# A change to a kernel

A Trainium2 kernel in raw Bass. Each change is traced through the code before it is run; then its result is given, and at the end why.

## The inputs

The reference program's inputs, by name, type and shape:

~~~text
L0_attn_a_x: float32 [32, 256, 128]
L0_attn_a_W_qkv: float32 [384, 128]
L0_attn_a_proj: float32 [16, 8, 128]
L0_attn_a_W_out: float32 [128, 128]
L0_attn_a_b_out: float32 [128]
L0_attn_b_wq: float32 [128, 128]
L0_attn_b_wk: float32 [128, 128]
L0_attn_b_wv: float32 [128, 256]
L0_attn_b_wg: float32 [128, 256]
L0_attn_b_wo: float32 [256, 128]
L0_ffn_wg_red: float32 [16, 128]
L0_ffn_wg: float32 [8, 16]
L0_ffn_w1: float32 [8, 128, 512]
L0_ffn_b1: float32 [8, 512]
L0_ffn_w2: float32 [8, 512, 128]
L0_ffn_b2: float32 [8, 128]
~~~

## The kernel

This version passes the check below. Parts that the changes do not touch are left out, as marked.

~~~python
from contextlib import ExitStack, contextmanager
import numpy as np
import concourse.bass as bass
from concourse import mybir
F32 = mybir.dt.float32
BF16 = mybir.dt.bfloat16
I32 = mybir.dt.int32
ALU = mybir.AluOpType
ACT = mybir.ActivationFunctionType
AX = mybir.AxisListType.X
ds = bass.ds
P = 128
NB = 32
TPB = 2
NT = NB * TPB
D = 128
EPS = 1e-5
H, HD, F = 16, 8, 128
KVW = HD + 1
CT = 32
U = 16
E, HID, GD = 8, 512, 16
HC = HID // P
HT = NT // 2
# ... lines 25 to 30 left out
RH, KD, VD = 8, 16, 256
# ... lines 32 to 56 left out
def known(b):
    return isinstance(b, int)
def build(nc, ap, out):
# ... lines 60 to 64 left out
    with ctx:
        bank = [ctx.enter_context(nc.psum_tensor(f"bank{i}", [P, 512], F32)) for i in range(8)]
# ... lines 67 to 70 left out
        buf = dict(
            bank=bank, xs=xs, xn_all=xn_all, ident=ident, next_stats=next_stats,
            xn=sb("xn", [P, TPB, D]), xnT=sb("xnT", [P, TPB * P]),
            stats=sb("stats", [P, TPB, 6]), both=sb("both", [P, TPB, 2]),
            diff=sb("diff", [P, TPB]), sq=sb("sq", [P, TPB]), mean=sb("mean", [P, TPB]), quarter=sb("quarter", [P, HT]),
            var=sb("var", [P, TPB]), rstd=sb("rstd", [P, TPB]), mhalf=sb("mhalf", [P, HT]),
# ... lines 77 to 89 left out
        with ExitStack() as c:
            shapes = dict(w4=[P, 4, D], wv=[P, VD], wgate=[P, VD], wo=[P, 2, D], tab=[P, 4, 256], tri=[P, P], quads=[P, 4],
                          octs=[P, RH])
            const = {n: c.enter_context(nc.sbuf_tensor(n, shape, F32)) for n, shape in shapes.items()}
# ... lines 94 to 102 left out
    bank = buf["bank"]
# ... lines 104 to 150 left out
            nc.tensor.matmul(bank[1][:, 0:E], wgr[:], wgT[:], start=True, stop=True).then_inc(pe_g, 1)
def stats_for_experts(nc, buf, b):
# ... lines 153 to 160 stand in the diff
        nc, buf = self.nc, self.buf
# ... lines 162 to 181 stand in the diff
        if not known(b) or b > 0:
# ... lines 183 to 195 stand in the diff
        last.then_inc(self.done, 1)
def load_bulk(sp, ap, buf, moe, bulk, part):
# ... lines 198 to 203 left out
    if part == 2:
        sp.dma_start(moe["U128"][:], ap["before"]).then_inc(bulk["w"], 16)
        sp.dma_start(moe["w2s"][:], ap["w2"]).then_inc(bulk["w"], 16)
        sp.dma_start(moe["b2bc"][:], ap["b2"].to_broadcast([P, E * D])).then_inc(bulk["w"], 16)
# ... lines 208 to 211 left out
def linear_attention(nc, ap, buf, moe, bulk, sem):
    bank, ident, xs = buf["bank"], buf["ident"], buf["xs"]
    RING, KV_BANK, AT_BANK, BT_BANK, MISC = bank[0:4], bank[4], bank[5], bank[6], bank[7]
    v_ps = AT_BANK[:, 0:TPB * D].rearrange("p (t h c) -> p t h c", t=TPB, h=H)
# ... lines 216 to 222 stand in the diff
        "xnT_ps", "xnT_sb", "qk_ps", "qk_sb", "rest", "mid", "lo"))
    stored, stacked = [S("stored0"), S("stored1")], [S("stacked0"), S("stacked1")]
    v_done, v_sb, feat, neg_act, neg_dve, expd, phi = (S(n) for n in (
        "v_ps", "v_sb", "feature", "neg_act", "neg_dve", "exp", "phi"))
    kv_done, kvT_sb, kvb_done, kv_sb, at_done, at_sb, bt_done, an_step, an_done = (S(n) for n in (
        "kv_ps", "kvT_sb", "kvb_ps", "kv_sb", "at_ps", "at_sb", "bt_ps", "an_step", "an"))
    anT_ps, anT_sb, y_done, biased, x_added = (S(n) for n in ("anT_ps", "anT_sb", "y_ps", "biased", "x_added"))
    bounce = nc.dram_tensor("a_bounce", (2, P, 3, 2, 256), BF16).ap()
    p_bounce = nc.dram_tensor("a_proj_bounce", (P, 3, F), BF16).ap()
    with ExitStack() as c:
# ... lines 233 to 237 left out
        qk, rest = sb("qk", [P, 2, 256]), sb("rest", [P, 2, 256])
        parts = sb("parts", [P, 3, 2, 256], BF16)
# ... lines 240 to 243 left out
        kphi, qphi = sb("kphi", [P, 8, 512]), sb("qphi", [P, 8, 512])
        kvS = sb("kvS", [P, H, CT])
        atS = sb("atS", [P, 2, 512])
        den, rec = sb("den", [P, TPB, H // 2]), sb("rec", [P, TPB, H // 2])
        an, anT = sb("an", [P, TPB, D]), sb("anT", [P, TPB * P])
# ... lines 249 to 257 left out
        def known(b):
            return isinstance(b, int)
        def holds(b, more):
            return not known(b) or b + more < NB
# ... lines 262 to 296 left out
        def _(pool):
            nc.gpsimd.memset(pstk[:], 0.0).then_inc(p_zero, 1)
# ... lines 299 to 307 stand in the diff
                pool.wait_ge(ln.done, b + 1)
                nc.gpsimd.tensor_tensor(xs[:, ds(2 * b, 2), :], xs[:, ds(2 * b, 2), :],
# ... lines 310 to 317 stand in the diff
            pool.wait_ge(ld, 64)
            ln.root(pool, 0)
            ln.scale_on_pool(pool, 0, xnT_ps)
# ... lines 321 to 327 stand in the diff
            def norm_transposes(b):
                pe.wait_ge(ln.done, b + 1)
                if not known(b) or b >= 1:
                    pe.wait_ge(qk_sb, 2 * b)
                if not known(b) or b >= 4:
                    pe.wait_ge(x_added, b - 3)
                for t in range(TPB):
                    last = nc.tensor.transpose(MISC[:, t * P:(t + 1) * P], buf["xn"][:, t, :], ident[:])
                last.then_inc(xnT_ps, 1)
# ... lines 337 to 348 left out
            def feature(b, p, s):
# ... lines 350 to 353 left out
                for j in range(2):
                    dst = RING[s % 4][:, j * 256:(j + 1) * 256]
# ... lines 356 to 375 left out
            def kv_transposes(b):
                pe.wait_ge(kvT_sb, b + 1)
                if not known(b) or b > 0:
                    pe.wait_ge(an_done, 2 * b)
# ... lines 380 to 396 stand in the diff
                if half:
                    pe.wait_ge(an_done, 2 * b + 1)
                for t in range(TPB):
                    for g in range(2):
                        last = nc.tensor.transpose(BT_BANK[:, (2 * t + g) * P:(2 * t + g + 1) * P],
                                                   atS[:, half, g * 256 + t * P:g * 256 + (t + 1) * P], ident[:])
                last.then_inc(bt_done, 1)
            def an_transposes(b):
                pe.wait_ge(an_done, 2 * b + 2)
                pe.wait_ge(qk_sb, 2 * (b + 4) if holds(b, 3) else 2 * NB)
# ... lines 407 to 409 left out
            def project(b):
                pe.wait_ge(anT_sb, b + 1)
                for t in range(TPB):
                    last = nc.tensor.matmul(y_ps[:, t, :], anT[:, t * P:(t + 1) * P], wout[:], start=True, stop=True)
                last.then_inc(y_done, 1)
            def body(b, p):
# ... lines 416 to 431 stand in the diff
                        back_transposes(b - 1, 1)
                    if s == 11 and before:
                        an_transposes(b - 1)
                    if s == 12 and holds(b, 2):
                        values(b + 2)
                    if s == 13:
# ... lines 438 to 445 stand in the diff
                norm_transposes(b)
                queries_keys(b, 0)
                queries_keys(b, 1)
                if b:
                    pe.wait_ge(v_sb, b)
                values(b)
# ... lines 452 to 462 stand in the diff
        @block.scalar
        def _(act):
            def copy_xnT(b):
# ... lines 466 to 468 left out
                nc.scalar.copy(buf["xnT"][:], MISC[:, 0:256]).then_inc(xnT_sb, 1)
            def copy_qk(b, p):
# ... lines 471 to 473 left out
                nc.scalar.copy(qk[:], MISC[:].rearrange("p (s n) -> p s n", s=2)).then_inc(qk_sb, 1)
            def high(b, p):
# ... lines 476 to 484 stand in the diff
                    act.wait_ge(kv_done, 4 * (b - 1))
                nc.scalar.copy(v32[:, p, :, :, 0:HD], v_ps).then_inc(v_sb, 1)
            def copy_kvT(b):
# ... lines 488 to 494 stand in the diff
                nc.scalar.copy(anT[:], MISC[:, 0:256]).then_inc(anT_sb, 1)
            def negative(b, s):
                act.wait_ge(feat, U * b + s + 1)
                nc.scalar.activation(neg[:, s % 4, :], RING[s % 4][:], ACT.Relu, scale=-1.0).then_inc(neg_act, 1)
            def exponential(b, s):
                if s % 2 == 0 or s == 9:
                    act.wait_ge(neg_act, (U // 2 + 1) * b + s // 2 + (2 if s >= 9 else 1))
                else:
                    act.wait_ge(neg_dve, (U // 2 - 1) * b + s // 2 + (0 if s > 9 else 1))
                nc.scalar.activation(ex[:, s % 4, :], neg[:, s % 4, :], ACT.Exp,
                                     scale=-1.0 if s % 2 == 0 or s == 9 else 1.0).then_inc(expd, 1)
            def body(b, p):
                before = not known(b) or b > 0
                for s in range(U):
# ... lines 509 to 514 left out
                    if s == 1 and holds(b, 2):
                        copy_xnT(b + 2)
                    if s == 3 and before:
                        copy_at(b - 1, 0)
                    if s == 4 and holds(b, 2):
                        copy_qk(b + 2, p)
                    if s == 5 and holds(b, 2):
# ... lines 522 to 529 stand in the diff
                        copy_kvT(b)
                    if s == 13 and holds(b, 2):
# ... lines 532 to 534 left out
            nc.scalar.copy(p_parts[:, 0], proj[:]).then_inc(p_split, 1)
            act.wait_ge(p_split, 2)
            nc.scalar.copy(p_parts[:, 1], p_rest[:]).then_inc(p_split, 1)
            for b in range(2):
# ... lines 539 to 545 stand in the diff
            exponential(b, U - 1)
# ... lines 547 to 550 left out
        def _(dve):
            def xn(t):
                return buf["xn"][:, t, :]
            def normalised(b):
                if not known(b) or b > 0:
                    dve.wait_ge(xnT_ps, b)
                ln.scale(dve, b, xn)
            def negative(b, s):
                dve.wait_ge(feat, U * b + s + 1)
                nc.vector.tensor_scalar_min(neg[:, s % 4, :], RING[s % 4][:], 0.0).then_inc(neg_dve, 1)
            def features(b, s):
                dve.wait_ge(expd, U * b + s + 1)
                if s < 8:
                    if not known(b) or b > 0:
                        dve.wait_ge(kv_done, 4 * b - 4 + s // 2 + 1)
                    dst = kphi[:, s, :]
# ... lines 567 to 591 stand in the diff
                nc.vector.tensor_tensor(xs[:, ds(2 * b, 2), :], y_ps, xs[:, ds(2 * b, 2), :],
                                        ALU.add).then_inc(x_added, 1)
            def body(b, p):
                before = not known(b) or b > 0
                for s in range(U):
# ... lines 597 to 600 left out
                    elif before:
                        features(b - 1, U - 2 + s)
                    if s == 6 and before:
                        normalise(b - 1, 0)
# ... lines 605 to 611 stand in the diff
                    if s == 13:
                        copy_kv(b)
                    if s == 15 and (not known(b) or b >= 2):
                        dve.wait_ge(x_added, b - 1)
# ... lines 616 to 621 stand in the diff
            dve.wait_ge(init, 1)
            dve.wait_ge(p_split, 1)
            nc.vector.tensor_tensor(p_rest[:], proj[:], p_parts[:, 0], ALU.subtract).then_inc(p_split, 1)
# ... lines 625 to 631 stand in the diff
            features(b, U - 2)
            features(b, U - 1)
            normalise(b, 0)
            normalise(b, 1)
            add(b)
            dve.wait_ge(x_added, NB)
            for b in (NB - 2, NB - 1):
# ... lines 639 to 646 left out
def expert_layer(nc, ap, buf, moe, sem, tag, const=None, out=None):
    back = NT if out is not None else HT
    bank, ident, xs, xn_all = buf["bank"], buf["ident"], buf["xs"], buf["xn_all"]
    S = lambda n: sem(f"{tag}_{n}")
    stat, power, normed = S("ln_stat"), S("ln_power"), S("normed")
    xnT_ps, xnT_sb, kept, lg_ps = S("xnT_ps"), S("xnT_sb"), S("kept"), S("logit_ps")
# ... lines 653 to 655 left out
    wl, xl, st = [S(f"ld_w{p}") for p in range(4)], [S(f"ld_x{p}") for p in range(4)], [S(f"st_y{p}") for p in range(4)]
    gat = [S(f"gather{i}") for i in range(8)]
    xT_ps, xT_sb, h_ps, h_sb, y_ps_done, y_sb = (S(n) for n in ("xT_ps", "xT_sb", "h_ps", "h_sb", "y_ps", "y_sb"))
    x_added, out_st, const_ld = S("x_added"), S("store_out"), S("ld_next")
    with ExitStack() as c:
        def sb(name, shape, dt=F32):
            return c.enter_context(nc.sbuf_tensor(f"{tag}_{name}", shape, dt))
        stats, both = buf["next_stats"], sb("both", [P, NT, 2])
        diff, sq, mean, var, rstd = (sb(n, [P, NT]) for n in ("diff", "sq", "mean", "var", "rstd"))
# ... lines 665 to 985 left out
def retention(nc, ap, buf, moe, const, sem):
    bank, ident, xs = buf["bank"], buf["ident"], buf["xs"]
    T_BANK, Q_BANK, VG_BANK = bank[0], bank[1], bank[2]
    S_BANK, D_BANK, O_BANK, OB_BANK = bank[3:5], bank[5], bank[6], bank[7]
    S = lambda n: sem(f"r_{n}")
    ln = Norm(nc, buf, sem, "r")
    fetched = [S(f"fetched{i}") for i in range(4)]
    xnT_ps, xnT_sb, a_ps, b_ps, v_ps, g_ps, v_sb, g_sb = (S(n) for n in (
        "xnT_ps", "xnT_sb", "a_ps", "b_ps", "v_ps", "g_ps", "v_sb", "g_sb"))
    turned, rotated, summed, prod_done, hi_done, rest_done, mid_done, lo_done = (S(n) for n in (
# ... lines 996 to 999 left out
    oT_sb, sq_sb, o_back, small_ps, small_step, ms_sb, root, gf_done, gated = (S(n) for n in (
        "oT_sb", "sq_sb", "o_back", "small_ps", "small_step", "ms_sb", "root", "gf", "gated"))
    gT_ps, gT_sb, y_ps, x_added = (S(n) for n in ("gT_ps", "gT_sb", "y_ps", "x_added"))
    bounce = nc.dram_tensor("r_bounce", (2, P, 3, 2, 256), BF16).ap()
    with ExitStack() as c:
        def sb(name, shape, dt=F32):
            return c.enter_context(nc.sbuf_tensor("r_" + name, shape, dt))
        w4, wv, wg, wo, tab, tri, quads, pairs = (const[n] for n in (
            "w4", "wv", "wgate", "wo", "tab", "tri", "quads", "octs"))
        xnT = sb("xnT", [P, 2, 256])
        r1, r2 = sb("r1", [P, 2, 256]), sb("r2", [P, 2, 256])
        qk, rest = sb("qk", [P, 2, 256]), sb("rest", [P, 2, 256])
        kcum, prod = sb("kcum", [P, 256]), sb("prod", [P, 2, 256])
        parts = sb("parts", [P, 3, 2, 256], BF16)
        stk = sb("stk", [NTERM * KD, 2, 2, RH, 256], BF16)
        v32, gate = sb("v32", [P, 2, TPB, RH, RHD]), sb("gate", [P, 2, TPB * RH, RHD])
        sT = sb("sT", [P, RH, SC])
        oTs, oSq = sb("oTs", [P, 512]), sb("oSq", [P, 512])
# ... lines 1018 to 1024 stand in the diff
            for b in range(FETCH_ROUNDS):
                body(b, b % 2)
            with eng.Fori(FETCH_ROUNDS // 2, NB // 2 - 2) as i:
                body(2 * i, 0)
                body(2 * i + 1, 1)
            for b in range(NB - 4, NB):
                body(b, b % 2)
        def known(b):
            return isinstance(b, int)
        def holds(b, more):
            return not known(b) or b + more < NB
        def after(b, n=0):
            return not known(b) or b > n
# ... lines 1038 to 1055 left out
        def _(pool):
            def rest_of(b):
                pool.wait_ge(hi_done, b + 1)
                nc.gpsimd.tensor_tensor(rest[:], qk[:], parts[:, 0], ALU.subtract).then_inc(rest_done, 1)
# ... lines 1060 to 1064 left out
            def low(b):
                pool.wait_ge(mid_done, b + 1)
                nc.gpsimd.tensor_tensor(parts[:, 2], rest[:], parts[:, 1], ALU.subtract).then_inc(lo_done, 1)
            def head_gates(b, p):
                pool.wait_ge(ms_sb, b + 1)
                nc.gpsimd.tensor_tensor(fac[:], ms[:], buf["mhalf"][:, 0:TPB * RH], ALU.pow).then_inc(root, 1)
                pool.wait_ge(root, b + 1)
                pool.wait_ge(g_sb, b + 1)
                if after(b):
                    pool.wait_ge(gated, b)
                nc.gpsimd.tensor_tensor(gf[:], gate[:, p], fac[:, :, None].to_broadcast([P, TPB * RH, RHD]),
                                        ALU.mult).then_inc(gf_done, 1)
            def fetch(first, count):
# ... lines 1078 to 1091 stand in the diff
            for b in range(2):
                ln.root(pool, b + 1)
                rest_of(b)
# ... lines 1095 to 1098 left out
            head_gates(NB - 1, 1)
        @block.tensor
        def _(pe):
            def norm_transposes(b, p):
# ... lines 1103 to 1111 stand in the diff
                    last = nc.tensor.transpose(T_BANK[:, t * P:(t + 1) * P], buf["xn"][:, t, :], ident[:])
                last.then_inc(xnT_ps, 1)
            def project(b, p, half):
                if half == 0:
                    pe.wait_ge(xnT_sb, b + 1)
                if half or after(b):
                    pe.wait_ge(turned, 2 * b + half)
                for side in range(2):
                    last = nc.tensor.matmul(Q_BANK[:, side * 256:(side + 1) * 256], w4[:, 2 * half + side, :],
# ... lines 1121 to 1130 stand in the diff
                last.then_inc(g_ps, 1)
# ... lines 1132 to 1138 stand in the diff
                last.then_inc(v_ps, 1)
            def scores(b, p, u):
                if u == 0:
                    pe.wait_ge(stacked[p], 16 * 2 * NTERM * ((b - p) // 2 + 1) if known(b) else 16 * NTERM * (b - p + 2))
                if after(b) or u >= 2:
# ... lines 1144 to 1157 left out
            def outputs(b, p, q):
                pe.wait_ge(off_sb, 4 * b + 2 * q + 2)
                pe.wait_ge(second_sb, 2 * b + q + 1)
                if q == 0:
                    pe.wait_ge(v_sb, b + 1)
                    if after(b):
                        pe.wait_ge(sq_sb, b)
                for r in range(4):
                    nc.tensor.matmul(O_BANK[RHD * r:RHD * (r + 1), q * 256:(q + 1) * 256], v32[:, p, 0, 4 * q + r, :],
                                     sT[:, 4 * q + r, 0:256], start=True, stop=False)
                for r in range(4):
                    last = nc.tensor.matmul(O_BANK[RHD * r:RHD * (r + 1), q * 256 + P:(q + 1) * 256], v32[:, p, 1, 4 * q + r, :],
                                            sT[:, 4 * q + r, 256:SC], start=False, stop=True)
                last.then_inc(o_ps, 1)
            def back_transposes(b):
                pe.wait_ge(oT_sb, b + 1)
                if after(b):
                    pe.wait_ge(gated, b)
                for t in range(TPB):
                    for q in range(2):
                        last = nc.tensor.transpose(OB_BANK[:, (2 * t + q) * P:(2 * t + q + 1) * P],
                                                   oTs[:, q * 256 + t * P:q * 256 + (t + 1) * P], ident[:])
# ... lines 1180 to 1195 stand in the diff
                pe.wait_ge(gated, b + 1)
                pe.wait_ge(xnT_sb, b + 4 if not known(b) or b + 4 <= NB else NB)
                for t in range(TPB):
                    for k in range(2):
                        last = nc.tensor.transpose(T_BANK[:, (2 * t + k) * P:(2 * t + k + 1) * P],
                                                   on[:, t, k * P:(k + 1) * P], ident[:])
# ... lines 1202 to 1208 stand in the diff
                                                wo[:, k, :], start=(k == 0), stop=(k == 1))
# ... lines 1210 to 1248 stand in the diff
            def copy_xnT(b, p):
                act.wait_ge(xnT_ps, b + 1)
                if not known(b) or b >= 2:
                    act.wait_ge(g_ps, b - 1)
                nc.scalar.copy(xnT[:, p, :], T_BANK[:, 0:256]).then_inc(xnT_sb, 1)
            def copy_v(b, p):
# ... lines 1255 to 1257 left out
                nc.scalar.copy(v32[:, p], VG_BANK[:].rearrange("p (t h c) -> p t h c", t=TPB, h=RH)).then_inc(v_sb, 1)
            def silu_g(b, p):
                act.wait_ge(g_ps, b + 1)
                if not known(b) or b >= 2:
                    act.wait_ge(gf_done, b - 1)
                nc.scalar.activation(gate[:, p], VG_BANK[:].rearrange("p (k c) -> p k c", c=RHD), ACT.Silu).then_inc(g_sb, 1)
            def high(b, p):
                act.wait_ge(rotated, b + 1)
                if after(b):
                    act.wait_ge(stored[1 - p], 8 * (b + p))
                nc.scalar.copy(parts[:, 0], qk[:]).then_inc(hi_done, 1)
            def middle(b):
                act.wait_ge(rest_done, b + 1)
                nc.scalar.copy(parts[:, 1], rest[:]).then_inc(mid_done, 1)
            def off_diagonal(b, u):
                act.wait_ge(first_sb, 4 * b + u + 1)
                nc.scalar.copy(sT[:, 2 * u:2 * u + 2, P:256],
                               S_BANK[u % 2][:].rearrange("p (h n) -> p h n", h=2)[:, :, P:256]).then_inc(off_sb, 1)
            def copy_oT(b):
                act.wait_ge(o_ps, 2 * b + 2)
                if after(b):
                    act.wait_ge(o_back, b)
                nc.scalar.copy(oTs[:], O_BANK[:]).then_inc(oT_sb, 1)
            def squares(b):
                if after(b):
                    act.wait_ge(small_ps, b + 1)
                nc.scalar.activation(oSq[:], O_BANK[:], ACT.Square).then_inc(sq_sb, 1)
            def copy_onT(b):
                act.wait_ge(gT_ps, b + 1)
                if after(b):
# ... lines 1288 to 1319 stand in the diff
            def xn(t):
                return buf["xn"][:, t, :]
            def normalised(b):
# ... lines 1323 to 1339 stand in the diff
            def first_diagonal(b, u):
                dve.wait_ge(s_ps, 4 * b + u + 1)
                if after(b):
                    dve.wait_ge(o_ps, 2 * b - 1 + u // 2)
                nc.vector.tensor_tensor(sT[:, 2 * u:2 * u + 2, 0:P],
                                        S_BANK[u % 2][:].rearrange("p (h n) -> p h n", h=2)[:, :, 0:P],
                                        tri[:, None, :].to_broadcast([P, 2, P]), ALU.mult).then_inc(first_sb, 1)
            def second_diagonal(b, q):
                dve.wait_ge(d_ps, 2 * b + q + 1)
                nc.vector.tensor_tensor(sT[:, 4 * q:4 * q + 4, 256:SC], D_BANK[:].rearrange("p (h n) -> p h n", h=4),
                                        tri[:, None, :].to_broadcast([P, 4, P]), ALU.mult).then_inc(second_sb, 1)
            def mean_square(b, p):
                dve.wait_ge(small_ps, b + 2)
                if after(b):
                    dve.wait_ge(root, b)
                nc.vector.tensor_tensor(ms[:], MS, d2[:, p, :], ALU.add).then_inc(ms_sb, 1)
            def denominators(b, p):
                dve.wait_ge(small_ps, b + 1)
                nc.vector.tensor_copy(dn[:], DEN).then_inc(small_step, 1)
                dve.wait_ge(small_step, 2 * b + 1)
                nc.vector.scalar_tensor_tensor(dn[:], dn[:], EPS, dn[:], ALU.mult, ALU.mult).then_inc(small_step, 1)
                dve.wait_ge(small_step, 2 * b + 2)
                nc.vector.tensor_scalar(d2[:, p, :], dn[:], EPS, None, ALU.max)
            def scale_heads(b):
                dve.wait_ge(o_back, b + 1)
                dve.wait_ge(gf_done, b + 1)
                if after(b):
                    dve.wait_ge(gT_ps, b)
                nc.vector.tensor_tensor(on[:].rearrange("p t c -> p (t c)"), OB_BANK[:],
                                        gf[:].rearrange("p k c -> p (k c)"), ALU.mult).then_inc(gated, 1)
            def add_fetched(k):
                dve.wait_ge(fetched[k], 128)
                for i in range(8):
                    add_rows(nc, buf, moe, HT + 8 * k + i)
            def add(b):
                dve.wait_ge(y_ps, b + 1)
                nc.vector.tensor_tensor(xs[:, ds(2 * b, 2), :], VG_BANK[:, 0:256].rearrange("p (t c) -> p t c", t=TPB),
# ... lines 1377 to 1400 stand in the diff
                if known(b) and b < FETCH_ROUNDS and b % 2:
                    add_fetched(b // 2)
                if known(b) and b == FETCH_ROUNDS - 1:
                    add_fetched(3)
            ln.stats(dve, 0)
# ... lines 1406 to 1415 stand in the diff
            for b in (NB - 2, NB - 1):
                stats_for_experts(nc, buf, b)
def tables():
    f = np.float32
    S = TPB * P
    angle = np.repeat(f(1.0) / f(10000.0) ** np.linspace(0.0, 1.0, KD // 2, dtype=f), 2).astype(f)
# ... lines 1422 to 1428 left out
    diff = idx[:, None] - idx[None, :]
# ... lines 1430 to 1433 left out
    tab = np.stack([c * row, c * scale * col, s * row, s * scale * col], 1).astype(f)
    quads = np.kron(np.eye(4), np.ones((RHD, 1))) / RHD
    octs = np.kron(np.eye(RH), np.ones((KD, 1)))
    return dict(
        tab=tab, tri=np.triu(np.ones((P, P), f)), quads=quads.astype(f), octs=octs.astype(f),
# ... lines 1439 to 1465 left out
~~~

## The check

Each version is built for the chip and then run in the instruction-level simulator with its race detector on. The run must end, and the outputs must be finite and agree with the reference within bounds. A version can fail by a data race, a semaphore race, a deadlock, NaN or inf, wrong values, a read of memory that it has not written, or a refusal by the build. The simulator fills memory that was never written with NaN and refuses most reads of bytes that still belong to an earlier tile.

## Change 1, to the kernel above

~~~diff
--- before.py
+++ after.py
@@ -153,8 +153,9 @@
     for t in range(TPB):
         nc.vector.bn_stats(buf["next_stats"][:, 2 * b + t, :], buf["xs"][:, 2 * b + t, :])
 class Norm:
-    def __init__(self, nc, buf, sem, tag):
-        self.nc, self.buf = nc, buf
+    def __init__(self, nc, buf, sem, tag, sums_on_pool=False):
+        self.nc, self.buf, self.sums_on_pool = nc, buf, sums_on_pool
+        self.stats_in, self.steps = (2, 8) if sums_on_pool else (4, 6)
         self.stat, self.power, self.done = sem(f"{tag}_ln_stat"), sem(f"{tag}_ln_power"), sem(f"{tag}_ln_done")
         self.centred = sem(f"{tag}_ln_centred")
     def stats(self, dve, b):
@@ -162,20 +163,29 @@
         for t in range(TPB):
             nc.vector.bn_stats(buf["stats"][:, t, :], buf["xs"][:, 2 * b + t, :]).then_inc(self.stat, 1)
         st = buf["stats"][:].rearrange("p t (o c) -> p t o c", o=2)
+        if self.sums_on_pool:
+            return
         dve.wait_ge(self.stat, 4 * b + 2)
         nc.vector.tensor_tensor(buf["both"][:], st[:, :, 0, 1:3], st[:, :, 1, 1:3], ALU.add).then_inc(self.stat, 1)
         nc.vector.tensor_tensor(buf["diff"][:], st[:, :, 0, 1], st[:, :, 1, 1], ALU.subtract).then_inc(self.stat, 1)
     def root(self, pool, b):
         nc, buf = self.nc, self.buf
-        pool.wait_ge(self.stat, 4 * b + 4)
+        pool.wait_ge(self.stat, self.stats_in * (b + 1))
+        n = self.steps * b
+        if self.sums_on_pool:
+            st = buf["stats"][:].rearrange("p t (o c) -> p t o c", o=2)
+            nc.gpsimd.tensor_tensor(buf["both"][:], st[:, :, 0, 1:3], st[:, :, 1, 1:3], ALU.add).then_inc(self.power, 1)
+            nc.gpsimd.tensor_tensor(buf["diff"][:], st[:, :, 0, 1], st[:, :, 1, 1], ALU.subtract).then_inc(self.power, 1)
+            n = n + 2
+            pool.wait_ge(self.power, n)
         nc.gpsimd.tensor_tensor(buf["sq"][:], buf["diff"][:], buf["diff"][:], ALU.mult).then_inc(self.power, 1)
         nc.gpsimd.tensor_scalar(buf["mean"][:], buf["both"][:, :, 0], 0.5, 0.0, ALU.mult, ALU.add).then_inc(self.power, 1)
         nc.gpsimd.tensor_scalar(buf["var"][:], buf["both"][:, :, 1], 1.0 / D, EPS, ALU.mult, ALU.add).then_inc(self.power, 1)
-        pool.wait_ge(self.power, 6 * b + 1)
+        pool.wait_ge(self.power, n + 1)
         nc.gpsimd.tensor_tensor(buf["sq"][:], buf["sq"][:], buf["quarter"][:, 0:TPB], ALU.mult).then_inc(self.power, 1)
-        pool.wait_ge(self.power, 6 * b + 4)
+        pool.wait_ge(self.power, n + 4)
         nc.gpsimd.tensor_tensor(buf["var"][:], buf["var"][:], buf["sq"][:], ALU.add).then_inc(self.power, 1)
-        pool.wait_ge(self.power, 6 * b + 5)
+        pool.wait_ge(self.power, n + 5)
         nc.gpsimd.tensor_tensor(buf["rstd"][:], buf["var"][:], buf["mhalf"][:, 0:TPB], ALU.pow).then_inc(self.power, 1)
     def scale_on_pool(self, pool, b, used):
         nc, buf = self.nc, self.buf
@@ -183,13 +193,13 @@
             pool.wait_ge(used, b)
         nc.gpsimd.tensor_tensor(buf["xn"][:], buf["xs"][:, ds(2 * b, 2), :],
                                 buf["mean"][:, :, None].to_broadcast([P, TPB, D]), ALU.subtract).then_inc(self.centred, 1)
-        pool.wait_ge(self.power, 6 * b + 6)
+        pool.wait_ge(self.power, self.steps * (b + 1))
         pool.wait_ge(self.centred, b + 1)
         nc.gpsimd.tensor_tensor(buf["xn"][:], buf["xn"][:],
                                 buf["rstd"][:, :, None].to_broadcast([P, TPB, D]), ALU.mult).then_inc(self.done, 1)
     def scale(self, dve, b, dst):
         nc, buf = self.nc, self.buf
-        dve.wait_ge(self.power, 6 * b + 6)
+        dve.wait_ge(self.power, self.steps * (b + 1))
         for t in range(TPB):
             last = nc.vector.tensor_scalar(dst(t), buf["xs"][:, 2 * b + t, :], buf["mean"][:, t:t + 1],
                                            buf["rstd"][:, t:t + 1], ALU.subtract, ALU.mult)
@@ -216,7 +226,7 @@
     back = BT_BANK[:].rearrange("p (t h c) -> p t h c", t=TPB, c=CT)
     y_ps = MISC[:, 0:TPB * D].rearrange("p (t c) -> p t c", t=TPB)
     S = lambda n: sem(f"a_{n}")
-    ln = Norm(nc, buf, sem, "a")
+    ln = Norm(nc, buf, sem, "a", sums_on_pool=True)
     ld, init, v_zero, p_split, p_stored, p_zero, p_stacked = (S(n) for n in (
         "ld", "init", "v_zero", "p_split", "p_stored", "p_zero", "p_stacked"))
     xnT_ps, xnT_sb, qk_ps, qk_sb, rest_done, mid_done, lo_done = (S(n) for n in (
@@ -299,9 +309,12 @@
             nc.gpsimd.memset(v32[:, :, :, :, HD:CT], 0.0).then_inc(v_zero, 1)
             pool.wait_ge(v_zero, 1)
             nc.gpsimd.memset(v32[:, :, :, :, HD:HD + 1], 1.0).then_inc(init, 1)
-            def split(b):
+            def rest_of(b):
                 pool.wait_ge(qk_sb, 2 * b + 2)
                 nc.gpsimd.tensor_tensor(rest[:], qk[:], parts[:, 0], ALU.subtract).then_inc(rest_done, 1)
+                pool.wait_ge(rest_done, b + 1)
+            def lower_parts(b):
+                nc.gpsimd.tensor_scalar(parts[:, 1], rest[:], 1.0, 0.0, ALU.mult, ALU.add).then_inc(mid_done, 1)
                 pool.wait_ge(mid_done, b + 1)
                 nc.gpsimd.tensor_tensor(parts[:, 2], rest[:], parts[:, 1], ALU.subtract).then_inc(lo_done, 1)
             def add_bias(b):
@@ -310,8 +323,10 @@
                                         bout[:, None, :].to_broadcast([P, TPB, D]), ALU.add).then_inc(biased, 1)
             def body(b, p):
                 if holds(b, 2):
-                    split(b + 2)
+                    rest_of(b + 2)
                 add_bias(b)
+                if holds(b, 2):
+                    lower_parts(b + 2)
                 if holds(b, 3):
                     ln.root(pool, b + 3)
                     ln.scale_on_pool(pool, b + 3, xnT_ps)
@@ -321,7 +336,8 @@
             for b in range(2):
                 ln.root(pool, b + 1)
                 ln.scale_on_pool(pool, b + 1, xnT_ps)
-                split(b)
+                rest_of(b)
+                lower_parts(b)
             rounds(pool, body)
         @block.tensor
         def _(pe):
@@ -380,17 +396,17 @@
                 for g in range(4):
                     last = nc.tensor.transpose(BT_BANK[:, g * P:(g + 1) * P], kvT[:, g * F:(g + 1) * F], ident[:])
                 last.then_inc(kvb_done, 1)
-            def attend(b, w):
-                pe.wait_ge(phi, U * b + 8 + w + 1)
-                if w == 0:
+            def attend(b, k):
+                pe.wait_ge(phi, U * b + 8 + 2 * k + 2)
+                if k == 0:
                     pe.wait_ge(kv_sb, b + 1)
                     pe.wait_ge(v_sb, b + 3 if holds(b, 2) else NB)
-                if w == 4:
+                if k == 2:
                     pe.wait_ge(at_sb, 2 * b + 1)
-                for j in range(2):
-                    r, g = 2 * (w % 2) + j, (w // 2) % 2
-                    last = nc.tensor.matmul(AT_BANK[CT * r:CT * (r + 1), g * 256:(g + 1) * 256], kvS[:, 2 * w + j, :],
-                                            qphi[:, w, j * 256:(j + 1) * 256], start=True, stop=True)
+                g = k % 2
+                for r in range(4):
+                    last = nc.tensor.matmul(AT_BANK[CT * r:CT * (r + 1), g * 256:(g + 1) * 256], kvS[:, 4 * k + r, :],
+                                            qphi[:, 2 * k + r // 2, r % 2 * 256:(r % 2 + 1) * 256], start=True, stop=True)
                 last.then_inc(at_done, 1)
             def back_transposes(b, half):
                 pe.wait_ge(at_sb, 2 * b + half + 1)
@@ -416,16 +432,16 @@
                 before = not known(b) or b > 0
                 for s in range(U):
                     feature(b, p, s)
-                    if s < 3 and before:
-                        attend(b - 1, s + 1)
+                    if s in (0, 2) and before:
+                        attend(b - 1, s // 2)
                     if s == 0 and holds(b, 2):
                         norm_transposes(b + 2)
                     if s in (2, 3) and holds(b, 2):
                         queries_keys(b + 2, s - 2)
                     if s == 5 and before:
                         back_transposes(b - 1, 0)
-                    if 4 <= s <= 7 and before:
-                        attend(b - 1, s)
+                    if s in (5, 7) and before:
+                        attend(b - 1, (s - 1) // 2)
                     if s in (5, 7, 9, 11):
                         key_value(b, p, (s - 5) // 2)
                     if s == 8 and before:
@@ -438,8 +454,6 @@
                         if before:
                             project(b - 1)
                         kv_transposes(b)
-                    if s == 15:
-                        attend(b, 0)
             pe.wait_ge(ld, 64)
             pe.wait_ge(init, 1)
             for b in range(2):
@@ -452,11 +466,11 @@
             pe.wait_ge(p_stacked, 16 * 2 * NTERM)
             rounds(pe, body)
             b = NB - 1
-            for w in range(1, 4):
-                attend(b, w)
+            for k in range(2):
+                attend(b, k)
             back_transposes(b, 0)
-            for w in range(4, 8):
-                attend(b, w)
+            for k in range(2, 4):
+                attend(b, k)
             back_transposes(b, 1)
             an_transposes(b)
             project(b)
@@ -476,9 +490,6 @@
                 if not known(b) or b > 0:
                     act.wait_ge(stored[1 - p], 8 * (b + p))
                 nc.scalar.copy(parts[:, 0], MISC[:].rearrange("p (s n) -> p s n", s=2)).then_inc(qk_sb, 1)
-            def middle(b):
-                act.wait_ge(rest_done, b + 1)
-                nc.scalar.copy(parts[:, 1], rest[:]).then_inc(mid_done, 1)
             def copy_v(b, p):
                 act.wait_ge(v_done, b + 1)
                 if not known(b) or b >= 2:
@@ -488,7 +499,7 @@
                 act.wait_ge(kv_done, 4 * b + 4)
                 nc.scalar.copy(kvT[:], KV_BANK[:]).then_inc(kvT_sb, 1)
             def copy_at(b, half):
-                act.wait_ge(at_done, 8 * b + 4 * half + 4)
+                act.wait_ge(at_done, 4 * b + 2 * half + 2)
                 nc.scalar.copy(atS[:, half, :], AT_BANK[:]).then_inc(at_sb, 1)
             def copy_anT(b):
                 act.wait_ge(anT_ps, b + 1)
@@ -522,8 +533,6 @@
                         high(b + 2, p)
                     if s == 7 and before:
                         copy_at(b - 1, 1)
-                    if s == 7 and holds(b, 2):
-                        middle(b + 2)
                     if s == 11 and before:
                         copy_anT(b - 1)
                     if s == 12:
@@ -539,7 +548,6 @@
                 copy_xnT(b)
                 copy_qk(b, b)
                 high(b, b)
-                middle(b)
                 copy_v(b, b)
             rounds(act, body)
             b = NB - 1
@@ -567,25 +575,26 @@
                 else:
                     w = s - 8
                     if not known(b) or b > 0:
-                        dve.wait_ge(at_done, 8 * b + w - 7)
+                        dve.wait_ge(at_done, 4 * b - 3 + w // 2)
                     dst = qphi[:, w, :]
                 nc.vector.scalar_tensor_tensor(dst, RING[s % 4][:], 0.0, ex[:, s % 4, :], ALU.max,
                                                ALU.add).then_inc(phi, 1)
             def copy_kv(b):
                 dve.wait_ge(kvb_done, b + 1)
-                nc.vector.tensor_copy(kvS[:], BT_BANK[:].rearrange("p (h c) -> p h c", c=CT)).then_inc(kv_sb, 1)
+                if known(b) and b == 0:
+                    dve.wait_ge(an_step, 1)
+                nc.vector.tensor_copy(kvS[:, :, 0:KVW],
+                                      BT_BANK[:].rearrange("p (h c) -> p h c", c=CT)[:, :, 0:KVW]).then_inc(kv_sb, 1)
             def normalise(b, half):
                 n = 2 * b + half
                 dve.wait_ge(bt_done, n + 1)
                 nc.vector.tensor_scalar(den[:], back[:, :, :, HD], 1e-8, None, ALU.add).then_inc(an_step, 1)
-                dve.wait_ge(an_step, 2 * n + 1)
+                dve.wait_ge(an_step, 2 * n + 2)
                 nc.vector.reciprocal(rec[:], den[:]).then_inc(an_step, 1)
-                dve.wait_ge(an_step, 2 * n + 2)
-                for t in range(TPB):
-                    dst = an[:, t, half * (D // 2):(half + 1) * (D // 2)].rearrange("p (h c) -> p h c", c=HD)
-                    last = nc.vector.tensor_tensor(dst, back[:, t, :, 0:HD],
-                                                   rec[:, t, :, None].to_broadcast([P, H // 2, HD]), ALU.mult)
-                last.then_inc(an_done, 1)
+                dve.wait_ge(an_step, 2 * n + 3)
+                dst = an[:, :, half * (D // 2):(half + 1) * (D // 2)].rearrange("p t (h c) -> p t h c", c=HD)
+                nc.vector.tensor_tensor(dst, back[:, :, :, 0:HD], rec[:, :, :, None].to_broadcast([P, TPB, H // 2, HD]),
+                                        ALU.mult).then_inc(an_done, 1)
             def add(b):
                 dve.wait_ge(y_done, b + 1)
                 dve.wait_ge(biased, b + 1)
@@ -605,7 +614,7 @@
                     if s == 7 and known(b) and b == 1:
                         dve.wait_ge(bulk["x"], 16 * (NT // 8 - 1))
                     if s == 7 and holds(b, 3):
-                        dve.wait_ge(ln.power, 6 * b + 18)
+                        dve.wait_ge(ln.power, 8 * b + 18)
                         ln.stats(dve, b + 3)
                     if s == 9 and before:
                         normalise(b - 1, 1)
@@ -616,6 +625,7 @@
                         stats_for_experts(nc, buf, b - 2)
                     if s == 13 and before:
                         add(b - 1)
+            nc.vector.memset(kvS[:], 0.0).then_inc(an_step, 1)
             dve.wait_ge(bulk["x0"], 16)
             ln.stats(dve, 0)
             dve.wait_ge(ld, 64)
@@ -625,7 +635,7 @@
             dve.wait_ge(p_split, 3)
             nc.vector.tensor_tensor(p_parts[:, 2], p_rest[:], p_parts[:, 1], ALU.subtract).then_inc(p_split, 1)
             for b in (1, 2):
-                dve.wait_ge(ln.power, 6 * b)
+                dve.wait_ge(ln.power, 8 * b - 6)
                 ln.stats(dve, b)
             rounds(dve, body)
             b = NB - 1
@@ -1018,7 +1028,7 @@
         dn, d2, ms = sb("dn", [P, TPB * RH]), sb("d2", [P, 2, TPB * RH]), sb("ms", [P, TPB * RH])
         fac, gf = sb("fac", [P, TPB * RH]), sb("gf", [P, TPB * RH, RHD])
         on, onT = sb("on", [P, TPB, VD]), sb("onT", [P, 4 * P])
-        MS, DEN = T_BANK[:, 256:256 + TPB * RH], T_BANK[:, 272:272 + TPB * RH]
+        MS, DEN = VG_BANK[:, 256:256 + TPB * RH], VG_BANK[:, 272:272 + TPB * RH]
         block = c.enter_context(nc.Block())
         FETCH_ROUNDS = 6
         def rounds(eng, body):
@@ -1078,14 +1088,14 @@
                 for i in range(first, first + count):
                     fetch_rows(pool, buf, moe, HT + i, fetched[i // 8])
             def body(b, p):
+                if holds(b, 3):
+                    ln.root(pool, b + 3)
                 if after(b):
                     head_gates(b - 1, 1 - p)
                 if holds(b, 2):
                     rest_of(b + 2)
                     weigh(b + 2, p)
                     low(b + 2)
-                if holds(b, 3):
-                    ln.root(pool, b + 3)
                 if known(b) and b < FETCH_ROUNDS:
                     fetch(8 + 4 * b, 4)
             ln.root(pool, 0)
@@ -1103,9 +1113,6 @@
                 pe.wait_ge(ln.done, b + 1)
                 if not known(b) or b >= 4:
                     pe.wait_ge(gT_sb, b - 3)
-                if not known(b) or b >= 2:
-                    pe.wait_ge(ms_sb, b - 2)
-                    pe.wait_ge(small_step, 2 * (b - 2) + 1)
                 if after(b):
                     pe.wait_ge(xnT_sb, b)
                 for t in range(TPB):
@@ -1121,10 +1128,7 @@
                                             xnT[:, p, :], start=True, stop=True)
                 last.then_inc((a_ps, b_ps)[half], 1)
             def gates(b, p):
-                pe.wait_ge(xnT_sb, b + 1)
                 pe.wait_ge(v_sb, b + 1)
-                if not known(b) or b >= 2:
-                    pe.wait_ge(x_added, b - 1)
                 for t in range(TPB):
                     last = nc.tensor.matmul(VG_BANK[:, t * VD:(t + 1) * VD], xnT[:, p, t * P:(t + 1) * P], wg[:],
                                             start=True, stop=True)
@@ -1132,7 +1136,11 @@
             def values(b, p):
                 pe.wait_ge(xnT_sb, b + 1)
                 if after(b):
-                    pe.wait_ge(g_sb, b)
+                    pe.wait_ge(small_step, 2 * b - 1)
+                if after(b, 1):
+                    pe.wait_ge(ms_sb, b - 1)
+                if after(b, 2):
+                    pe.wait_ge(x_added, b - 2)
                 for t in range(TPB):
                     last = nc.tensor.matmul(VG_BANK[:, t * VD:(t + 1) * VD], xnT[:, p, t * P:(t + 1) * P], wv[:],
                                             start=True, stop=True)
@@ -1180,16 +1188,16 @@
                 last.then_inc(o_back, 1)
             def mean_squares(b):
                 pe.wait_ge(sq_sb, b + 1)
-                if after(b):
-                    pe.wait_ge(gT_sb, b)
+                pe.wait_ge(g_sb, b + 2 if not known(b) or b + 2 <= NB else NB)
                 for t in range(TPB):
                     for q in range(2):
-                        nc.tensor.matmul(T_BANK[:, 256 + 8 * t + 4 * q:260 + 8 * t + 4 * q],
+                        nc.tensor.matmul(VG_BANK[:, 256 + 8 * t + 4 * q:260 + 8 * t + 4 * q],
                                          oSq[:, q * 256 + t * P:q * 256 + (t + 1) * P], quads[:], start=True, stop=True)
             def sums(b, p):
                 pe.wait_ge(prod_done, b + 1)
+                pe.wait_ge(g_sb, b + 1)
                 for t in range(TPB):
-                    last = nc.tensor.matmul(T_BANK[:, 272 + 8 * t:280 + 8 * t], prod[:, p, t * P:(t + 1) * P], pairs[:],
+                    last = nc.tensor.matmul(VG_BANK[:, 272 + 8 * t:280 + 8 * t], prod[:, p, t * P:(t + 1) * P], pairs[:],
                                             start=True, stop=True)
                 last.then_inc(small_ps, 1)
             def gated_transposes(b):
@@ -1202,7 +1210,7 @@
                 last.then_inc(gT_ps, 1)
             def output_product(b):
                 pe.wait_ge(gT_sb, b + 1)
-                pe.wait_ge(v_sb, b + 3 if not known(b) or b + 3 <= NB else NB)
+                pe.wait_ge(g_sb, b + 3 if not known(b) or b + 3 <= NB else NB)
                 for t in range(TPB):
                     for k in range(2):
                         last = nc.tensor.matmul(VG_BANK[:, t * D:(t + 1) * D], onT[:, (2 * t + k) * P:(2 * t + k + 1) * P],
@@ -1210,39 +1218,45 @@
                 last.then_inc(y_ps, 1)
             def body(b, p):
                 scores(b, p, 0)
-                scores(b, p, 1)
-                if after(b):
-                    back_transposes(b - 1)
+                if holds(b, 2):
+                    norm_transposes(b + 2, p)
+                if after(b, 1):
+                    output_product(b - 2)
+                if after(b):
                     mean_squares(b - 1)
                 sums(b, p)
-                gates(b, p)
-                scores(b, p, 2)
-                scores(b, p, 3)
-                if holds(b, 2):
-                    norm_transposes(b + 2, p)
-                outputs(b, p, 0)
+                scores(b, p, 1)
                 if holds(b, 2):
                     project(b + 2, p, 0)
+                if after(b):
+                    back_transposes(b - 1)
+                scores(b, p, 2)
+                if holds(b, 2):
+                    project(b + 2, p, 1)
+                outputs(b, p, 0)
+                scores(b, p, 3)
                 if holds(b, 1):
                     values(b + 1, 1 - p)
+                if after(b):
+                    gated_transposes(b - 1)
                 outputs(b, p, 1)
-                if holds(b, 2):
-                    project(b + 2, p, 1)
-                if after(b):
-                    gated_transposes(b - 1)
-                    output_product(b - 1)
+                if holds(b, 1):
+                    gates(b + 1, 1 - p)
             for b in range(2):
                 norm_transposes(b, b)
                 project(b, b, 0)
                 project(b, b, 1)
             values(0, 0)
+            gates(0, 0)
             rounds(pe, body)
             b = NB - 1
+            output_product(b - 1)
+            mean_squares(b)
+            nc.tensor.matmul(VG_BANK[:, 288:296], oSq[:, 0:P], pairs[:], start=True, stop=True).then_inc(small_ps, 1)
             back_transposes(b)
-            mean_squares(b)
-            nc.tensor.matmul(T_BANK[:, 288:296], oSq[:, 0:P], pairs[:], start=True, stop=True).then_inc(small_ps, 1)
             gated_transposes(b)
             pe.wait_ge(x_added, NB - 1)
+            pe.wait_ge(ms_sb, NB)
             output_product(b)
         @block.scalar
         def _(act):
@@ -1288,32 +1302,31 @@
                     act.wait_ge(y_ps, b)
                 nc.scalar.copy(onT[:], T_BANK[:]).then_inc(gT_sb, 1)
             def body(b, p):
-                if after(b):
-                    copy_oT(b - 1)
-                    squares(b - 1)
                 off_diagonal(b, 0)
-                off_diagonal(b, 1)
-                silu_g(b, p)
-                off_diagonal(b, 2)
-                off_diagonal(b, 3)
                 if holds(b, 2):
                     copy_xnT(b + 2, p)
+                off_diagonal(b, 1)
+                off_diagonal(b, 2)
+                if holds(b, 2):
+                    high(b + 2, p)
                 if holds(b, 1):
                     copy_v(b + 1, 1 - p)
-                if holds(b, 2):
-                    high(b + 2, p)
+                off_diagonal(b, 3)
                 if after(b):
                     copy_onT(b - 1)
                 if holds(b, 2):
                     middle(b + 2)
+                copy_oT(b)
+                if holds(b, 1):
+                    silu_g(b + 1, 1 - p)
+                squares(b)
             for b in range(2):
                 copy_xnT(b, b)
                 high(b, b)
                 middle(b)
             copy_v(0, 0)
+            silu_g(0, 0)
             rounds(act, body)
-            copy_oT(NB - 1)
-            squares(NB - 1)
             copy_onT(NB - 1)
         @block.vector
         def _(dve):
@@ -1323,17 +1336,16 @@
                 if after(b):
                     dve.wait_ge(xnT_ps, b)
                 ln.scale(dve, b, xn)
+            def turn(b, half):
+                dve.wait_ge((a_ps, b_ps)[half], b + 1)
+                nc.vector.tensor_tensor((r1, r2)[half][:], Q_BANK[:].rearrange("p (s n) -> p s n", s=2),
+                                        tab[:, 2 * half:2 * half + 2, :], ALU.mult).then_inc(turned, 1)
             def rotate(b):
-                dve.wait_ge(a_ps, b + 1)
-                nc.vector.tensor_tensor(r1[:], Q_BANK[:].rearrange("p (s n) -> p s n", s=2), tab[:, 0:2, :],
-                                        ALU.mult).then_inc(turned, 1)
-                dve.wait_ge(b_ps, b + 1)
-                nc.vector.tensor_tensor(r2[:], Q_BANK[:].rearrange("p (s n) -> p s n", s=2), tab[:, 2:4, :],
-                                        ALU.mult).then_inc(turned, 1)
                 dve.wait_ge(turned, 2 * b + 2)
                 if after(b):
                     dve.wait_ge(lo_done, b)
                 nc.vector.tensor_tensor(qk[:], r1[:], r2[:], ALU.add).then_inc(rotated, 1)
+            def running_sum(b):
                 dve.wait_ge(rotated, b + 1)
                 nc.vector.tensor_tensor_scan(kcum[:], moe["ones"][:, 0:1].to_broadcast([P, 256]), qk[:, 1, :], 0.0,
                                              ALU.mult, ALU.add).then_inc(summed, 1)
@@ -1377,24 +1389,29 @@
                                         xs[:, ds(2 * b, 2), :], ALU.add).then_inc(x_added, 1)
             def body(b, p):
                 first_diagonal(b, 0)
+                if holds(b, 3):
+                    ln.stats(dve, b + 3)
+                if after(b, 1):
+                    add(b - 2)
+                if after(b):
+                    mean_square(b - 1, 1 - p)
+                denominators(b, p)
                 first_diagonal(b, 1)
                 second_diagonal(b, 0)
-                if after(b):
-                    mean_square(b - 1, 1 - p)
-                denominators(b, p)
-                if after(b, 1):
-                    add(b - 2)
                 if holds(b, 2):
-                    normalised(b + 2)
+                    turn(b + 2, 0)
                 first_diagonal(b, 2)
+                if holds(b, 2):
+                    turn(b + 2, 1)
+                    rotate(b + 2)
+                if after(b):
+                    scale_heads(b - 1)
                 first_diagonal(b, 3)
                 second_diagonal(b, 1)
                 if holds(b, 2):
-                    rotate(b + 2)
-                if after(b):
-                    scale_heads(b - 1)
+                    running_sum(b + 2)
                 if holds(b, 3):
-                    ln.stats(dve, b + 3)
+                    normalised(b + 3)
                 if after(b, 1):
                     dve.wait_ge(x_added, b - 1)
                     stats_for_experts(nc, buf, b - 2)
@@ -1406,10 +1423,14 @@
             for b in range(2):
                 normalised(b)
                 ln.stats(dve, b + 1)
+                turn(b, 0)
+                turn(b, 1)
                 rotate(b)
+                running_sum(b)
+            normalised(2)
             rounds(dve, body)
+            add(NB - 2)
             mean_square(NB - 1, 1)
-            add(NB - 2)
             scale_heads(NB - 1)
             add(NB - 1)
             dve.wait_ge(x_added, NB)
~~~

### Trace

**Step 1, hunks in order.**
- `Norm`: new flag `sums_on_pool`. With it `stat` rises 2 per batch, `power` rises 8, and `both`/`diff` are made on Pool.
- Linear attention sets the flag. `split` becomes `rest_of` and `lower_parts`, and Pool writes `parts[:, 1]`.
- `attend` takes four steps `k` instead of eight, so `at_done` rises 4 per batch. Its calls move.
- ACT loses `middle`; `copy_at` counts are rescaled.
- DVE: `features` counts change, `copy_kv` copies 9 of 32 columns, `kvS` is zeroed at start, `an_step` shifts by 1, and `normalise` becomes one instruction.
- Retention: MS/DEN move from `T_BANK` to `VG_BANK` columns 256 to 287. All five engine bodies are reordered, and the waits of `norm_transposes`, `gates`, `values`, `mean_squares`, `sums` and `output_product` change.

**Step 2, Norm counts.** With n = 8b+2, `sq` brings `power` to n+1, `mean` and `var` to n+3, second `sq` to n+4, second `var` to n+5 and `rstd` to 8b+8. May `stats` be overwritten early? `dve.wait_ge(ln.power, 8 * b + 18)` precedes `ln.stats(dve, b + 3)`, and batch b+2's two sums end at 8(b+2)+2 = 8b+18. The prologue's `8 * b - 6` gives 2 and 10, the same points for batches 0 and 1. The counts agree.

**Step 3, splits.** `middle` took with it the wait on `rest_done`; `rest_of` now ends with `pool.wait_ge(rest_done, b + 1)`. Could `parts[:, 1]` still be feeding the previous store? `high` waits on `stored` before raising `qk_sb`, and `rest_of` waits on `qk_sb`. Pool touches only SBUF here, so that hunk is closed.

**Step 4, attend.** With w = 2k + r//2 and j = r%2, `kvS[:, 4 * k + r, :]` equals the old `2 * w + j`, and the row and column slots match too. Batch b rewrites `qphi[w]` after `at_done` reaches 4b-3+w//2, exactly the count after `attend(b-1, w//2)`. `copy_at` needs 4b+2 for half 0, supplied by k=1 at s=2 before ACT's s=3 copy. For k=3, `phi` 16b+16 is reached by `features(b-1, U - 2 + s)` at DVE's s=1 in the next body, well before PE's s=7.

**Step 5, kvS and normalise.** Who writes columns 9 to 31? `nc.vector.memset(kvS[:], 0.0)` does, and `copy_kv(0)` waits `an_step` 1. The memset makes the `normalise` counts 2n+2 and 2n+3, as written. The combined output has partition plus t, h, c, and its two inputs have matching shapes; the instruction layout allows 3-D patterns, so no illegal operand is apparent. The wait of `values` on AT_BANK lies in left-out lines.

**Step 6, retention's Norm.** `ln.stats(b+3)` runs in DVE body b after `normalised(b+2)` at the end of body b-1, which waits `power` 6(b+2)+6. Thus `both` and `diff` are free. `root(b+3)` cannot overwrite `mean` before that scale, because its `stat` count follows it on DVE. The prologue's `normalised(2)` finds `xnT_ps` at 2 and Pool's `root(2)` done.

**Step 7, cycles.** For b=5, PE's `output_product(3)` needs `gT_sb` 4 and `g_sb` 6, both from ACT body 4. ACT's `high(7)` needs `rotate(7)`, which needs `project(7, p, 1)`, issued after `scores(5, p, 2)`; that step's ACT partners precede `high`. `scale_heads(4)` needs `head_gates(4)`, fed by `mean_square(4)` earlier on DVE. `gated_transposes(4)` comes later on PE. For b=0 the calls guarded by `after` vanish. No cycle appears.

**Step 8, VG_BANK across `values`.** The dropped `g_sb` wait is covered: `values(b+1)` waits `small_step` 2b+1, which follows `sums(b)`, which waits `g_sb` b+1. It also waits `ms_sb` b and `x_added` b-1, covering all three DVE readers of the bank. `gates` follows `v_sb`. This edge holds.

**Step 9, VG_BANK inside one body.** PE issues `output_product(b - 2)`, then `mean_squares(b - 1)`, then `sums(b, p)`. The first writes columns 0 to 255 and raises `y_ps` to b-1. The next two write `VG_BANK[:, 256 + ...]` and `VG_BANK[:, 272 + 8 * t:...]`, on all partitions of that same bank. DVE meanwhile runs `add(b - 2)`: `dve.wait_ge(y_ps, b + 1)` with its argument b-2, so b-1, then reads `VG_BANK[:, 0:256]`.

Does anything hold PE until that read ends? `mean_squares(b-1)` waits only `sq_sb` b and `g_sb` b+1; `sums(b)` waits `prod_done` b+1 and `g_sb` b+1. All are ACT and Pool results available independently of `add`. `x_added` is awaited only later, in `values`. Does DVE wait for PE's small products first? No: `add` stands before `mean_square`, whose `small_ps` wait would have done so.

First trip: b=2. `output_product(0)` makes `y_ps` 1, releasing `add(0)`, while PE may start `mean_squares(1)` with `sq_sb` 2 and `g_sb` 3. A middle trip, b=16, is identical with `y_ps` 15. The epilogue repeats it: `output_product(NB-2)`, `mean_squares(NB-1)` and the column-288 matmul beside `add(NB - 2)`.

**Step 10, do disjoint columns save it?** The bank holds 512 fp32 columns, so both ranges are in one bank and in every quadrant. The Trainium skill, PSUM page, states that a TensorE write and a VectorE access on the same bank and quadrant at once collide even at disjoint columns, and that the hardware does not arbitrate.

The kernel itself orders such pairs elsewhere. `off_diagonal` waits on `first_sb` although it reads other columns of `S_BANK` than `first_diagonal`. The new epilogue adds `pe.wait_ge(ms_sb, NB)` before writing columns 0 to 255. In the old layout the small products lay in `T_BANK`, away from `add`, so this pair is new.

**Step 11, remaining banks.** `T_BANK`: `norm_transposes` waits `gT_sb` and `xnT_sb`, and `gated_transposes` waits `xnT_sb`. `O_BANK`: `outputs` waits `sq_sb` b, and `copy_oT` and `squares` follow both halves. `Q_BANK`: each half follows `turned`. These remain ordered.

**Step 12, forecast.** The one fault found is the unordered VectorE read of `VG_BANK` by `add(b-2)` against PE's `mean_squares(b-1)` and `sums(b)`. It recurs from b=2 on, and no semaphore path orders it either way. Values would otherwise agree. The race detector should report a PSUM bank conflict; the remaining doubt is whether it counts disjoint columns of one bank.

Verdict before the run: it fails with a data race (chance of passing: 24 in 100).

### Result

The version failed with a data race.

~~~text
PsumBankConflict: PSUM bank conflict (core 0): DVE READ(bank2) and the earlier PE WRITE(bank2) both use PSUM bank 2, partitions 0-31, and nothing orders them: the earlier instruction is PE instruction #4232 and engine DVE is only synchronized with PE instructions through #4226.
Prior Instruction I-7677 :  PE Matmult out=[dt.float32@bank2_set+280:[[512, 128], [1, 8]]] in=[dt.float32@octs_set:[[8, 128], [1, 8]], dt.float32@r_prod_set+128:[[512, 128], [1, 128]]] start_tensor_calc=True stop_tensor_calc=True tile_size=(128, 128) tile_position=(0, 0)  update:S[r_small_ps]++1
Current Instruction I-9202 : DVE TensorTensor wait:S[r_y_ps]>=1 out=[dt.float32@xs_set:[[8192, 128], [1, 256]]] in=[dt.float32@bank2_set:[[512, 128], [1, 256]], dt.float32@xs_set:[[8192, 128], [1, 256]]] op=AluOpType.add  update:S[r_x_added]++1
~~~

## Trying a fix

Step 9 found this fault. Bank 2 is `VG_BANK`; the waiting read is `add(0)`, with `r_y_ps` at 1. PE #4232, output +280, is the t=1 matmul of `sums(2)`, six instructions past #4226, the end of `output_product(0)`. `add` must follow `mean_square`, in body and epilogue.

~~~diff
--- before.py
+++ after.py
@@ -1392,8 +1392,8 @@
                 if holds(b, 3):
                     ln.stats(dve, b + 3)
+                if after(b):
+                    mean_square(b - 1, 1 - p)
                 if after(b, 1):
                     add(b - 2)
-                if after(b):
-                    mean_square(b - 1, 1 - p)
                 denominators(b, p)
                 first_diagonal(b, 1)
@@ -1430,6 +1430,6 @@
             normalised(2)
             rounds(dve, body)
+            mean_square(NB - 1, 1)
             add(NB - 2)
-            mean_square(NB - 1, 1)
             scale_heads(NB - 1)
             add(NB - 1)
~~~

`mean_square(b - 1)` waits `small_ps` b+1, raised by `sums(b)` after both small products; the epilogue's count NB+1 covers the column-288 matmul. `add` then reads a bank PE has left, and `values(b + 1)` still waits `x_added` b-1. No count changes. PE needs nothing from `add` before `small_ps`, so no cycle arises. The remaining risk is a later fault in the reordered retention, perhaps in its epilogue, that the first conflict hid. Chance of passing: 84 in 100.

The patched version passed the check.

The run confirms the order cures the conflict; the patched version was not run on a chip. "`add` must follow `mean_square`" is too strong: a PE wait on `x_added` before `mean_squares` would also order the pair. The patch also puts `add` behind the `root` wait of `mean_square`. The epilogue hunk was not tested alone.

## Why change 1 failed

The deciding rule comes from the message and the PSUM page of the Trainium skill: a TensorE write and a VectorE read of one bank and quadrant need an order, even at disjoint columns. Before the change the small products lay in `T_BANK`, so `add` shared no bank with them.

On a chip, that page reports `PSUM_COLLISION` and wrong reads when such accesses overlap.

The trace in hindsight. Step 9 decided it: it named the reported pair and its first trip, b=2. It also named the epilogue variant, `add(NB - 2)` beside the small products, which the second hunk of the patched version orders.

Two statements of step 1 are false. It says that all five engine bodies of retention are reordered, but the diff reorders four, those of Pool, PE, ACT and DVE. It also says that `normalise` becomes one instruction, but three remain: only its two multiplies become one. Nothing in the verdict rests on either.

Step 9's statement that `prod_done` is a Pool result rests on left-out lines; step 5 leaves a wait of `values` open for the same reason. The result settles step 12's doubt: the checker does count disjoint columns of one bank.

To carry over. When PE results move into another PSUM bank, pair each moved matmul, and each read of its result, with every access of that bank by another engine in the same 32-partition quadrants, disjoint columns included, and look for a semaphore path that orders each pair. A reader's wait for its own producer does not cover matmuls issued after that producer.
